# A change to a kernel

A Trainium2 kernel in raw Bass for eight cores. Each change is traced through the code before it is run; then its result is given, and at the end why.

## The inputs

From the reference program:

~~~python
kernel_name = 'mk_seq_preln_d1_jaxref_2048_c44570'
def setup_inputs(seed: int = 0):
    np.random.seed(seed)
    _w = jnp.asarray
    def _L0_attn_setup():
        import jax, jax.numpy as jnp
        import numpy as np
        B, T, D_MODEL = (4, 2048, 2048)
        NUM_HEADS, HEAD_SIZE = (16, 128)
        MODEL_SIZE = 2048
        key = jax.random.key(seed)
        ks = jax.random.split(key, 9)
        s = 0.02 / np.sqrt(D_MODEL)
        so = 0.02 / np.sqrt(NUM_HEADS * HEAD_SIZE)
        return {'query': jax.random.normal(ks[0], (B, T, D_MODEL), jnp.float32), 'w_q': jax.random.normal(ks[1], (D_MODEL, NUM_HEADS * HEAD_SIZE), jnp.float32) * s, 'b_q': jnp.zeros((NUM_HEADS * HEAD_SIZE,), jnp.float32), 'w_k': jax.random.normal(ks[2], (D_MODEL, NUM_HEADS * HEAD_SIZE), jnp.float32) * s, 'b_k': jnp.zeros((NUM_HEADS * HEAD_SIZE,), jnp.float32), 'w_v': jax.random.normal(ks[3], (D_MODEL, NUM_HEADS * HEAD_SIZE), jnp.float32) * s, 'b_v': jnp.zeros((NUM_HEADS * HEAD_SIZE,), jnp.float32), 'w_o': jax.random.normal(ks[4], (NUM_HEADS * HEAD_SIZE, MODEL_SIZE), jnp.float32) * so, 'b_o': jnp.zeros((MODEL_SIZE,), jnp.float32)}
    _L0_attn_in = _L0_attn_setup()
    def _L0_ffn_setup():
        import jax, jax.numpy as jnp
        import numpy as np
        B, S, D, H = (4, 2048, 2048, 8192)
        def fwht(x):
            orig_shape = x.shape
            n = orig_shape[-1]
            x = x.reshape(-1, n)
            h = 1
            while h < n:
                xb = x.reshape(-1, n // (2 * h), 2, h)
                a = xb[:, :, 0, :]
                b = xb[:, :, 1, :]
                x = jnp.stack([a + b, a - b], axis=2).reshape(-1, n)
                h *= 2
            scale = jnp.asarray(1.0 / np.sqrt(n), dtype=x.dtype)
            return (x * scale).reshape(orig_shape)
        key = jax.random.key(seed)
        kx, k1, k2, k3 = jax.random.split(key, 4)
        x = jax.random.normal(kx, (B, S, D), dtype=jnp.float32)
        W1 = jax.random.normal(k1, (H, D), dtype=jnp.float32) * (1.0 / np.sqrt(D))
        W2 = jax.random.normal(k2, (D, H), dtype=jnp.float32) * (1.0 / np.sqrt(H))
        W3 = jax.random.normal(k3, (H, D), dtype=jnp.float32) * (1.0 / np.sqrt(D))
        return {'x': x, 'W1': W1, 'W2': W2, 'W3': W3}
    _L0_ffn_in = _L0_ffn_setup()
    _d = {
        "L0_attn_query": _L0_attn_in["query"],
        "L0_attn_w_q": _L0_attn_in["w_q"],
        "L0_attn_b_q": _L0_attn_in["b_q"],
        "L0_attn_w_k": _L0_attn_in["w_k"],
        "L0_attn_b_k": _L0_attn_in["b_k"],
        "L0_attn_w_v": _L0_attn_in["w_v"],
        "L0_attn_b_v": _L0_attn_in["b_v"],
        "L0_attn_w_o": _L0_attn_in["w_o"],
        "L0_attn_b_o": _L0_attn_in["b_o"],
        "L0_ffn_W1": _L0_ffn_in["W1"],
        "L0_ffn_W2": _L0_ffn_in["W2"],
        "L0_ffn_W3": _L0_ffn_in["W3"],
    }
    _x0 = _d["L0_attn_query"]
    _d["L0_attn_query"] = jax.random.normal(jax.random.fold_in(jax.random.key(seed), 1), (4, 2048, 2048), dtype=_x0.dtype)
    del _x0
    return _d
~~~

## The kernel

This version passes the check below. Parts that the changes do not touch are left out, as marked.

~~~python
import contextlib
import numpy as np
import ml_dtypes
import concourse.bass as bass
import concourse.mybir as mybir
from concourse.bass_utils import run_bass_kernel_spmd
F32 = mybir.dt.float32
BF16 = mybir.dt.bfloat16
AF = mybir.ActivationFunctionType
ALU = mybir.AluOpType
D = 2048
T = 2048
TQ = 1024
NH = 16
HD = 128
HF = 8192
NDC = D // 128
NTC = T // 128
NQC = TQ // 128
NHB = HF // 128
NG = 8
SCALE = float(1.0 / np.sqrt(HD))
FW_SCALE = float(1.0 / np.sqrt(HF))
EPS = 1e-5
KB = 1024
AR_BYTES = 207 * KB
SPLIT = 60
LAG = 12
def key_cols(s):
    return 256 * (s + 1)
def fills(u):
    s = u % 8
    first = (u // 8) * 20 + (2 * s if s < 4 else 8 + 3 * (s - 4))
    return list(range(first, first + (2 if s < 4 else 3)))
def butterfly_order():
    def ready(base, size):
        if size == 1:
            return []
        h = size // 2
        return ready(base, h) + ready(base + h, h) + [(i, h, base + size - 1) for i in range(base, base + h)]
    body = [p for p in ready(0, 32) + ready(32, 32) if p[2] < SPLIT]
    late = [p[:2] for p in ready(32, 32) if p[2] >= SPLIT]
    steps, at = [], 0
    for n in range(2 * SPLIT + 2):
        now = []
        while at < len(body) and len(now) < 4 and body[at][2] <= (n - 3) // 2:
            now.append(body[at])
            at += 1
        steps.append(now)
    assert at == len(body), at
    return steps, late, [(i, 32) for i in range(32)]
def butterfly_places(pairs):
    place = list(range(NHB))
    free = NHB
    moves = []
    for i, dist in pairs:
        a, b = place[i], place[i + dist]
        moves.append((a, b, free))
        place[i], place[i + dist], free = free, a, b
    return moves, place
def ffn_sequence():
    return ([(hb, qb) for hb in range(SPLIT) for qb in range(2)] +
            [(hb, qb) for qb in range(2) for hb in range(SPLIT, NHB)])
def down_sequence():
    out = [(0, c) for c in range(LAG)]
    for c in range(LAG, 64):
        out += [(0, c), (1, c - LAG)]
    return out + [(1, c) for c in range(64 - LAG, 64)]
def build_nc():
    nc = bass.Bass("TRN2", target_bir_lowering=False)
    x_h = nc.dram_tensor("x", [T, D], F32, kind="ExternalInput").ap()
    wq_h = nc.dram_tensor("wq", [NG * 128, NDC * 256], F32, kind="ExternalInput").ap()
    wk_h = nc.dram_tensor("wk", [NG * 128, NDC * 256], F32, kind="ExternalInput").ap()
    wv_h = nc.dram_tensor("wv", [NG * 128, NDC * 256], F32, kind="ExternalInput").ap()
    wo_h = nc.dram_tensor("wo", [4 * 128, 16 * 512], F32, kind="ExternalInput").ap()
    bqkv_h = nc.dram_tensor("bqkv", [128, 48], F32, kind="ExternalInput").ap()
    bob_h = nc.dram_tensor("bob", [128, D], F32, kind="ExternalInput").ap()
    w13_h = nc.dram_tensor("w13", [NHB * 128, 2 * D], F32, kind="ExternalInput").ap()
    w2_h = nc.dram_tensor("w2", [64 * 128, 4 * 512], F32, kind="ExternalInput").ap()
    mask_h = nc.dram_tensor("maskt", [128, 256], F32, kind="ExternalInput").ap()
    h128_h = nc.dram_tensor("h128", [128, 128], BF16, kind="ExternalInput").ap()
    idb_h = nc.dram_tensor("identb", [128, 128], BF16, kind="ExternalInput").ap()
    out_h = nc.dram_tensor("out", [TQ, D], F32, kind="ExternalOutput").ap()
    x1_hbm = nc.dram_tensor("x1_spill", [TQ, D], F32, kind="Internal").ap()
    x_own = x_h.rearrange("(t w p) n -> p t w n", w=2, p=128)
    steps, late, top = butterfly_order()
    body_pairs = [p[:2] for now in steps for p in now]
    moves, place = butterfly_places(body_pairs + late + top)
    n_body = len(body_pairs)
    n_late = len(late)
    ffn_seq = ffn_sequence()
# ... lines 92 to 94 left out
    def top_done(half, i):
        if half == 0:
            return 2 * (n_body + n_late + 2 * i + 1)
        return 2 * (n_body + 2 * n_late + 32 + i + 1)
    es = contextlib.ExitStack()
    with es:
        arena = es.enter_context(nc.sbuf_tensor("arena", [128, AR_BYTES], mybir.dt.uint8))[:, :]
        psum = es.enter_context(nc.psum_tensor("pfd", [128, 4096], F32))[:, :]
        psum_bf = psum.bitcast(BF16)
        pair = [psum[:, i * 1024:(i + 1) * 1024] for i in range(4)]
        def view(off, dtype, elems):
            size = 4 if dtype == F32 else 2
            assert off + elems * size <= AR_BYTES, (off, elems)
            return arena[:, off:off + elems * size].bitcast(dtype)
        def pf(bank):
            return psum[:, bank * 512:(bank + 1) * 512]
        def pbf(bank):
            return psum_bf[:, bank * 1024:(bank + 1) * 1024]
        identb = view(0, BF16, 128)
# ... lines 114 to 121 left out
        bn6 = view(1024, F32, NQC * 4 * 6)
# ... lines 123 to 127 left out
        mv = view(2304, F32, NQC * 2)
        sd2 = view(2368, F32, NQC)
        rs2 = view(2432, F32, NQC)
        kT_g = [view(192 * KB, BF16, 2 * T), view(4 * KB, BF16, 2 * T)]
        qT_g = [view((12 + 4 * i) * KB, BF16, 2 * TQ) for i in range(2)]
        v_g = [view((20 + 8 * i) * KB, BF16, NTC * 256) for i in range(2)]
        pr = [view((36 + 4 * i) * KB, BF16, T) for i in range(3)]
        ptT = [view(48 * KB, BF16, 8 * 512), view(56 * KB, BF16, 16 * 512)]
        ptT3 = [ptT[i].rearrange("p (c q) -> p c q", q=512) for i in range(2)]
        xlnT = view(72 * KB, BF16, NDC * T)
        xlnT3 = xlnT.rearrange("p (c t) -> p c t", c=NDC)
        xlnT5 = xlnT.rearrange("p (c s w t) -> p c s w t", c=NDC, w=2, t=128)
        attnT = view(136 * KB, BF16, NDC * TQ)
        wk_s = view(168 * KB, BF16, NDC * 256)
        wq_s = view(176 * KB, BF16, NDC * 256)
        wv_s = view(184 * KB, BF16, NDC * 256)
        mask_sb = view(200 * KB, F32, 256)
        xrow = [view(at * KB, F32, D) for at in (136, 144, 152, 160, 56, 64, 4)]
        n_x = len(xrow)
        xln = pr
        bob_s = view(192 * KB, F32, D)
        x1 = view(72 * KB, F32, NQC * D)
        x1_3 = x1.rearrange("p (t n) -> p t n", t=NQC)
        wo_sv = [view((168 + 16 * i) * KB, BF16, 16 * 512) for i in range(2)]
        xln2 = [view(68 * KB, BF16, D), view(202 * KB, BF16, D)]
        xln2T = [view((4 + 16 * i) * KB, BF16, NDC * 512) for i in range(2)]
        xln2T3 = [v.rearrange("p (c t) -> p c t", c=NDC) for v in xln2T]
        w13_s = [view((36 + 8 * i) * KB, BF16, 2 * D) for i in range(4)]
        silu_sb = [view((68 + i) * KB, BF16, 512) for i in range(2)]
        slot_at = [136 + 2 * i for i in range(32)] + [72 + 2 * i for i in range(32)] + [200]
        hid = [view(at * KB, BF16, TQ) for at in slot_at]
        ring_at = [202, 4, 8, 12, 16, 36, 40, 44, 48, 52, 56, 20, 24, 28, 32]
        ring_free = [0, 124, 124, 124, 124, 125, 125, 126, 126, 127, 127, 128, 128, 128, 128]
        ring = [view(at * KB, BF16, 4 * 512) for at in ring_at]
        out_sb = [view((60 + 2 * i) * KB, F32, 512) for i in range(4)]
        n_ring = len(ring)
        def sem(name):
            return es.enter_context(nc.semaphore(name))
        d_ident, d_const = sem("d_ident"), sem("d_const")
        d_x = [sem(f"d_x{i}") for i in range(n_x)]
        d_wq, d_wk, d_wv = sem("d_wq"), sem("d_wk"), sem("d_wv")
        d_wo = [sem(f"d_wo{i}") for i in range(2)]
        d_pt = [sem(f"d_pt{i}") for i in range(4)]
        d_bob, d_x1out = sem("d_bob"), sem("d_x1out")
        d_xres = [sem(f"d_xres{i}") for i in range(4)]
        d_w13 = [sem(f"d_w13_{i}") for i in range(4)]
        d_w2 = [sem(f"d_w2_{i}") for i in range(n_ring)]
        d_x1in = [sem(f"d_x1in{i}") for i in range(4)]
        d_out = [sem(f"d_out{i}") for i in range(4)]
        p_ln1, p_kq, p_v, p_qk = sem("p_ln1"), sem("p_kq"), sem("p_v"), sem("p_qk")
        p_av, p_o, p_ln2 = sem("p_av"), sem("p_o"), sem("p_ln2")
        p_gl, p_h, p_down, p_w2free = sem("p_gl"), sem("p_h"), sem("p_down"), sem("p_w2free")
        a_sd1, a_ap1, a_ev1 = sem("a_sd1"), sem("a_ap1"), sem("a_ev1")
        a_kq, a_exp = sem("a_kq"), sem("a_exp")
        a_sd2, a_ev2, a_silu, a_h = sem("a_sd2"), sem("a_ev2"), sem("a_silu"), sem("a_h")
        v_set, v_bn1, v_mv1, v_rs1, v_nb1, v_ap1 = (sem("v_set"), sem("v_bn1"), sem("v_mv1"), sem("v_rs1"),
                                                    sem("v_nb1"), sem("v_ap1"))
        v_v, v_mask, v_max, v_rl, v_scale = sem("v_v"), sem("v_mask"), sem("v_max"), sem("v_rl"), sem("v_scale")
        v_attn = sem("v_attn")
        v_x1, v_bn, v_mv, v_rs2, v_ap2 = sem("v_x1"), sem("v_bn"), sem("v_mv"), sem("v_rs2"), sem("v_ap2")
        v_hid, v_bf, v_out = sem("v_hid"), sem("v_bf"), sem("v_out")
        g_xb = sem("g_xb")
        block = es.enter_context(nc.Block())
        @block.sync
        def _(e):
            def load_x(tc):
                e.dma_start(out=xrow[tc % n_x][:, :],
                            in_=x_h[tc * 128:(tc + 1) * 128, :]).then_inc(d_x[tc % n_x], 16)
# ... lines 196 to 198 left out
                e.wait_ge(v_ap1, tc - n_x + 1)
                e.wait_ge(a_ap1, tc - n_x + 1)
                load_x(tc)
            for U in range(8 * NH):
                s, head = U % 8, U // 8
                grp = s // 4
                if U == 16 * (NG - 1) + 8:
                    e.dma_start(out=bob_s[:, :], in_=bob_h[:, :]).then_inc(d_bob, 16)
                e.wait_ge(v_scale, U + 1)
                if head > 0 and s % 4 == 0:
                    e.wait_ge(p_av, 2 * head - 1 + grp)
                e.dma_start_transpose(out=ptT3[grp][:, 0:2 * s + 2, (s % 4) * 128:(s % 4 + 1) * 128],
                                      in_=pr[U % 3][:, 0:key_cols(s)]).then_inc(d_pt[U % 4], 16)
            for t in range(NQC):
                e.wait_ge(v_x1, 24 + t + 1)
                e.dma_start(out=x1_hbm[t * 128:(t + 1) * 128, :],
                            in_=x1[:, t * D:(t + 1) * D]).then_inc(d_x1out, 16)
            e.wait_ge(d_x1out, 16 * NQC)
            e.wait_ge(p_gl, n_ffn)
            for g in range(8):
                db, half = g // 2, g % 2
                cols = slice(db * 512, (db + 1) * 512)
                for q in range(4):
                    t = half * 4 + q
# ... lines 223 to 234 left out
        def _(e):
            for g in range(NG):
# ... lines 237 to 241 left out
                if g == 1:
                    e.wait_ge(p_kq, 10)
                elif g > 1:
                    e.wait_ge(p_kq, 12 * (g - 1) + 8)
                e.dma_start(out=wk_s[:, :], in_=wk_h[rows, :]).then_inc(d_wk, 16)
# ... lines 247 to 250 left out
                e.dma_start(out=wq_s[:, :], in_=wq_h[rows, :]).then_inc(d_wq, 16)
                if g > 0:
                    e.wait_ge(p_v, 16 * g)
                    e.dma_start(out=wv_s[:, :], in_=wv_h[rows, :]).then_inc(d_wv, 16)
            e.wait_ge(p_kq, 12 * NG)
            e.dma_start(out=wo_sv[0][:, :], in_=wo_h[0:128, :]).then_inc(d_wo[0], 16)
            e.wait_ge(p_v, 16 * NG)
            for db in range(4):
                e.dma_start(out=x1_3[:, :, db * 512:(db + 1) * 512],
                            in_=x_own[:, :, 0, db * 512:(db + 1) * 512]).then_inc(d_xres[db], 16)
            e.wait_ge(d_bob, 16)
            for db in range(4):
                e.wait_ge(d_xres[db], 16)
                for t in range(NQC):
                    part = x1[:, t * D + db * 512:t * D + (db + 1) * 512]
                    e.tensor_tensor(out=part, in0=part, in1=bob_s[:, db * 512:(db + 1) * 512],
                                    op=ALU.add).then_inc(g_xb, 1)
            e.wait_ge(p_v, 16 * NG)
            e.wait_ge(g_xb, 32)
            e.dma_start(out=wo_sv[1][:, :], in_=wo_h[128:256, :]).then_inc(d_wo[1], 16)
            for db in range(2, 4):
                e.wait_ge(p_o, 8 * (db - 1))
                e.dma_start(out=wo_sv[db - 2][:, :],
                            in_=wo_h[db * 128:(db + 1) * 128, :]).then_inc(d_wo[db - 2], 16)
            e.wait_ge(p_av, 2 * NH)
            for hb in range(NHB):
                if hb >= 4:
                    e.wait_ge(p_gl, 2 * (hb - 4) + 2)
                e.dma_start(out=w13_s[hb % 4][:, :],
                            in_=w13_h[hb * 128:(hb + 1) * 128, :]).then_inc(d_w13[hb % 4], 16)
            for c in range(64):
                r = c % n_ring
                if c == 0:
                    e.wait_ge(p_ln2, NQC)
                elif c < n_ring:
                    e.wait_ge(p_gl, ring_free[r])
                elif (c - n_ring) % 16 == 15:
                    e.wait_ge(p_down, 8 * ((c - n_ring) // 16) + 8)
                else:
                    e.wait_ge(p_w2free, c - n_ring + 1 - (c - n_ring) // 16)
                e.dma_start(out=ring[r][:, :], in_=w2_h[c * 128:(c + 1) * 128, :]).then_inc(d_w2[r], 16)
        @block.tensor
        def _(e):
            def kq_part(it, n, is_k, i, dcs):
                if dcs[0] == 0:
# ... lines 296 to 298 left out
                    elif it >= 2:
                        e.wait_ge(v_v, 16 * it - 1 + n)
                    if is_k and i == 0:
                        e.wait_ge(d_wk, 16 * (it + 1))
# ... lines 303 to 315 left out
                if dcs[-1] == NDC - 1:
                    ins.then_inc(p_kq, 1)
            def v_group(it, tc, bank):
                if tc == 0:
                    e.wait_ge(d_wv, 16 * (it + 1))
                for dc in range(NDC):
                    ins = e.matmul(pf(bank)[:, 0:256], xlnT3[:, dc, tc * 128:(tc + 1) * 128],
                                   wv_s[:, dc * 256:(dc + 1) * 256],
                                   start=(dc == 0), stop=(dc == NDC - 1))
                ins.then_inc(p_v, 1)
            e.wait_ge(d_ident, 16)
            n = 0
            for j in range(NTC + 1):
                if j < NTC:
# ... lines 330 to 333 left out
                    for dc in range(NDC):
                        ins = e.transpose(pbf(2 * (j % 2) + dc // 8)[:, (dc % 8) * 128:(dc % 8 + 1) * 128],
                                          xln[j % 3][:, dc * 128:(dc + 1) * 128], identb[:, :])
                    ins.then_inc(p_ln1, 1)
                if j >= 1:
                    e.wait_ge(a_ev1, 2 * j)
                    if j >= 3:
                        e.wait_ge(v_v, j - 2)
                    v_group(0, j - 1, 6 + (j - 1) % 2)
                if j >= 1 and j % 4 == 0:
# ... lines 344 to 346 left out
                if j >= 1 and j % 8 == 0:
                    for hh in range(2):
                        kq_part(0, n, False, 2 * (j // 8 - 1) + hh, range(NDC))
                        n += 1
            def fill(it, f):
                if f < 24:
                    n, part = f // 2, f % 2
                    kq_part(it, n, n < 8, n if n < 8 else n - 8, range(8 * part, 8 * part + 8))
                else:
                    tc = f - 24
                    if tc < 2:
                        e.wait_ge(a_kq, 12 * it + 11 + tc)
                    else:
                        e.wait_ge(v_v, 16 * it + tc - 1)
                    v_group(it, tc, 4 + tc % 2)
            def logits(U):
                s, head = U % 8, U // 8
                g, hh = head // 2, head % 2
                if U % 16 == 0:
                    e.wait_ge(a_kq, 12 * (g + 1))
                if s == 0 or s >= 4:
                    if U > 0:
                        e.wait_ge(a_exp, U)
                elif U > 1:
                    e.wait_ge(a_exp, U - 1)
                base = 1024 * (s % 2) if s < 4 else 0
                for lo in range(0, key_cols(s), 512):
                    hi = min(lo + 512, key_cols(s))
                    ins = e.matmul(psum[:, base + lo:base + hi],
                                   qT_g[g % 2][:, hh * TQ + s * 128:hh * TQ + (s + 1) * 128],
                                   kT_g[g % 2][:, hh * T + lo:hh * T + hi], start=True, stop=True)
                ins.then_inc(p_qk, 1)
            def weighted_values(head, grp):
                g, hh = head // 2, head % 2
                for k in range(4):
                    e.wait_ge(d_pt[k], 16 * (2 * head + grp + 1))
                e.wait_ge(v_v, 16 * (g + 1))
                if 2 * head + grp > 0:
                    e.wait_ge(v_attn, 2 * head + grp)
                last = 8 * grp + 7
                for c in range(last + 1):
                    lo = 128 * max(0, c // 2 - 4 * grp)
                    ins = e.matmul(pf(7)[:, lo:512],
                                   v_g[g % 2][:, c * 256 + hh * 128:c * 256 + (hh + 1) * 128],
                                   ptT[grp][:, c * 512 + lo:(c + 1) * 512],
                                   start=(c == 0), stop=(c == last))
                ins.then_inc(p_av, 1)
            for U in range(8 * NH):
                s, it = U % 8, U // 16 + 1
                units = fills(U % 16) if it < NG else []
                logits(U)
                for f in units[0:2]:
                    fill(it, f)
                if s == 6:
                    weighted_values(U // 8, 0)
                if U > 2 and s == 2:
                    weighted_values(U // 8 - 1, 1)
                for f in units[2:]:
                    fill(it, f)
            weighted_values(NH - 1, 1)
            e.wait_ge(v_attn, 2 * NH)
            def ln2_transposes(t):
                e.wait_ge(v_ap2, t + 1)
                if t >= 2:
                    e.wait_ge(a_ev2, 2 * (t - 1))
                for dc in range(NDC):
                    ins = e.transpose(pbf(4 + 2 * (t % 2) + dc // 8)[:, (dc % 8) * 128:(dc % 8 + 1) * 128],
                                      xln2[t % 2][:, dc * 128:(dc + 1) * 128], identb[:, :])
                ins.then_inc(p_ln2, 1)
            for db in range(4):
                e.wait_ge(d_wo[db % 2], 16 * (db // 2 + 1))
                for t in range(NQC):
                    n = db * 8 + t
                    if n >= 4:
                        e.wait_ge(v_x1, n - 3)
                    for hc in range(16):
                        ins = e.matmul(pf(n % 4), attnT[:, hc * TQ + t * 128:hc * TQ + (t + 1) * 128],
                                       wo_sv[db % 2][:, hc * 512:(hc + 1) * 512],
                                       start=(hc == 0), stop=(hc == 15))
                    ins.then_inc(p_o, 1)
                    if db == 3 and t >= 2:
                        ln2_transposes(t - 2)
            def hadamard(k, slot, lo, hi):
                if k >= 2:
                    e.wait_ge(a_h, k - 1)
                for h in range(lo, hi):
                    ins = e.matmul(pf(4 + 2 * (k % 2) + h - lo), h128_s[:, :],
                                   hid[slot][:, h * 512:(h + 1) * 512], start=True, stop=True)
                ins.then_inc(p_h, 1)
            e.wait_ge(v_x1, 32)
            for n, (hb, qb) in enumerate(ffn_seq):
                if qb == 0:
                    e.wait_ge(d_w13[hb % 4], 16 * (hb // 4 + 1))
# ... lines 440 to 446 left out
                for dc in range(NDC):
# ... lines 448 to 450 left out
                    ins = e.matmul(pf(2 * (n % 2) + 1), w[:, D + dc * 128:D + (dc + 1) * 128], rhs,
                                   start=(dc == 0), stop=(dc == NDC - 1))
                ins.then_inc(p_gl, 1)
                if n == 0:
                    ln2_transposes(6)
# ... lines 456 to 467 left out
            for half, c in down_seq:
# ... lines 469 to 472 left out
                if db == 0:
                    e.wait_ge(v_bf, top_done(half, 2 * part + 1))
                if half == 1 and c == 0:
                    e.wait_ge(a_h, 2 * NHB - SPLIT)
                for q in range(4):
# ... lines 478 to 484 left out
                    if part == 15:
                        ins.then_inc(p_down, 1)
                if half == 1 and part < 15:
                    ins.then_inc(p_w2free, 1)
        @block.scalar
        def _(e):
            def kq_evict(it, n, is_k, i):
                b, hh = i // 2, i % 2
                head = 2 * it + hh
                e.wait_ge(p_kq, 12 * it + n + 1)
                if it >= 2 and n == 0:
                    e.wait_ge(p_qk, 16 * (it - 1))
                if is_k:
                    e.activation(out=kT_g[it % 2][:, hh * T + b * 512:hh * T + (b + 1) * 512], in_=pf(4 + n % 2),
                                 func=AF.Identity, bias=bk_s[:, head:head + 1]).then_inc(a_kq, 1)
                else:
                    e.activation(out=qT_g[it % 2][:, hh * TQ + b * 512:hh * TQ + (b + 1) * 512], in_=pf(4 + n % 2),
                                 func=AF.Identity, bias=bqs_s[:, head:head + 1], scale=SCALE).then_inc(a_kq, 1)
# ... lines 503 to 537 left out
            def fill_evict(it, f):
                if f < 24 and f % 2 == 1:
                    n = f // 2
                    kq_evict(it, n, n < 8, n if n < 8 else n - 8)
            for U in range(8 * NH):
# ... lines 543 to 550 left out
                e.activation(out=pr[U % 3][:, 0:key_cols(s)], in_=psum[:, base:base + key_cols(s)], func=AF.Exp,
                             bias=nmax[:, U % 4:U % 4 + 1], accum_out=lsum[:, U % 4:U % 4 + 1]).then_inc(a_exp, 1)
                for f in units[1:]:
                    fill_evict(it, f)
            def ln2_evict(t):
                e.wait_ge(p_ln2, t + 1)
                if t == 0:
                    e.wait_ge(g_xb, 32)
                for part in range(2):
                    e.activation(out=xln2T3[t // 4][:, part * 8:(part + 1) * 8, (t % 4) * 128:(t % 4 + 1) * 128],
                                 in_=pbf(4 + 2 * (t % 2) + part).rearrange("p (c t) -> p c t", c=8),
                                 func=AF.Copy).then_inc(a_ev2, 1)
            for t in range(NQC):
                e.wait_ge(v_mv, t + 1)
                e.activation(out=sd2[:, t:t + 1], in_=mv[:, 2 * t + 1:2 * t + 2],
                             func=AF.Sqrt, bias=eps_col[:, :]).then_inc(a_sd2, 1)
                if t >= 2:
                    ln2_evict(t - 2)
            def hadamard_evict(k, slot, lo, hi):
                e.wait_ge(p_h, k + 1)
                e.activation(out=hid[slot][:, lo * 512:hi * 512],
                             in_=pair[2 + k % 2][:, 0:(hi - lo) * 512],
                             func=AF.Identity, scale=FW_SCALE).then_inc(a_h, 1)
            for n, (hb, qb) in enumerate(ffn_seq):
# ... lines 575 to 577 left out
                if n == 0:
                    e.wait_ge(p_ln2, NQC - 1)
                e.activation(out=silu_sb[n % 2][:, :], in_=pf(2 * (n % 2)), func=AF.Silu).then_inc(a_silu, 1)
                if n == 0:
                    ln2_evict(6)
# ... lines 583 to 591 left out
        def _(e):
            e.memset(eps_col[:, :], EPS).then_inc(v_set, 1)
            for i in range(NTC + 4):
                if i < NTC:
                    e.wait_ge(d_x[i % n_x], 16 * (i // n_x + 1))
                    for q in range(4):
                        at = (i % 2) * 24 + q * 6
                        e.bn_stats(bn1[:, at:at + 6], xrow[i % n_x][:, q * 512:(q + 1) * 512]).then_inc(v_bn1, 1)
                    e.wait_ge(v_bn1, 4 * i + 4)
                    e.bn_aggr(mv1[:, 2 * i:2 * i + 2], bn1[:, (i % 2) * 24:(i % 2 + 1) * 24]).then_inc(v_mv1, 1)
                if 1 <= i <= NTC:
                    t = i - 1
# ... lines 604 to 617 left out
                if i >= 4:
                    t = i - 4
                    e.wait_ge(p_v, t + 1)
                    e.tensor_copy(v_g[0][:, t * 256:(t + 1) * 256], pf(6 + t % 2)[:, 0:256]).then_inc(v_v, 1)
            def v_evict(it, f):
                if f >= 24:
                    tc = f - 24
                    e.wait_ge(p_v, 16 * it + tc + 1)
                    if tc == 0 and it >= 2:
                        e.wait_ge(p_av, 4 * (it - 1))
                    e.tensor_copy(v_g[it % 2][:, tc * 256:(tc + 1) * 256], pf(4 + tc % 2)[:, 0:256]).then_inc(v_v, 1)
            def attention_out(head, grp):
                e.wait_ge(p_av, 2 * head + grp + 1)
                e.tensor_scalar(out=attnT[:, head * TQ + grp * 512:head * TQ + (grp + 1) * 512], in0=pf(7),
                                scalar1=bv_s[:, head:head + 1], scalar2=None, op0=ALU.add).then_inc(v_attn, 1)
            for U in range(8 * NH):
                s, it = U % 8, U // 16 + 1
                units = fills(U % 16) if it < NG else []
                col = slice(U % 4, U % 4 + 1)
                base = 1024 * (s % 2) if s < 4 else 0
                last = psum[:, base + key_cols(s) - 256:base + key_cols(s)]
                e.wait_ge(p_qk, U + 1)
                e.tensor_tensor(out=last, in0=last, in1=mask_sb[:, :], op=ALU.add).then_inc(v_mask, 1)
                e.wait_ge(v_mask, U + 1)
                e.tensor_reduce(nmax[:, col], psum[:, base:base + key_cols(s)], axis=mybir.AxisListType.X,
                                op=ALU.max, negate=True).then_inc(v_max, 1)
                for f in units[0:2]:
                    v_evict(it, f)
                e.wait_ge(a_exp, U + 1)
                e.reciprocal(rl[:, col], lsum[:, col]).then_inc(v_rl, 1)
                e.wait_ge(v_rl, U + 1)
                probs = pr[U % 3][:, 0:key_cols(s)]
                e.tensor_scalar(out=probs, in0=probs, scalar1=rl[:, col], scalar2=None,
                                op0=ALU.mult).then_inc(v_scale, 1)
                if s == 6:
                    attention_out(U // 8, 0)
                if U > 2 and s == 2:
                    attention_out(U // 8 - 1, 1)
                for f in units[2:]:
                    v_evict(it, f)
            attention_out(NH - 1, 1)
            def ln2_apply(t):
                e.wait_ge(a_sd2, t + 1)
                e.reciprocal(rs2[:, t:t + 1], sd2[:, t:t + 1]).then_inc(v_rs2, 1)
                if t >= 2:
                    e.wait_ge(p_ln2, t - 1)
                e.wait_ge(v_rs2, t + 1)
                e.tensor_scalar(out=xln2[t % 2][:, :], in0=x1[:, t * D:(t + 1) * D],
                                scalar1=mv[:, 2 * t:2 * t + 1], scalar2=rs2[:, t:t + 1],
                                op0=ALU.subtract, op1=ALU.mult).then_inc(v_ap2, 1)
            for db in range(4):
                for t in range(NQC):
                    n = db * 8 + t
                    part = x1[:, t * D + db * 512:t * D + (db + 1) * 512]
                    e.wait_ge(p_o, n + 1)
                    e.wait_ge(g_xb, n + 1)
                    e.tensor_tensor(out=part, in0=part, in1=pf(n % 4), op=ALU.add).then_inc(v_x1, 1)
                    e.wait_ge(v_x1, n + 1)
                    e.bn_stats(bn6[:, (t * 4 + db) * 6:(t * 4 + db + 1) * 6], part).then_inc(v_bn, 1)
                    if db == 3:
                        e.wait_ge(v_bn, n + 1)
                        e.bn_aggr(mv[:, 2 * t:2 * t + 2], bn6[:, t * 24:(t + 1) * 24]).then_inc(v_mv, 1)
                        if t >= 1:
                            ln2_apply(t - 1)
            ln2_apply(7)
            def product(n):
                hb, qb = ffn_seq[n]
                e.wait_ge(a_silu, n + 1)
                if n == 0:
                    e.wait_ge(d_x1out, 16 * NQC)
                e.tensor_tensor(out=hid[hb][:, qb * 512:(qb + 1) * 512], in0=silu_sb[n % 2][:, :],
                                in1=pf(2 * (n % 2) + 1), op=ALU.mult).then_inc(v_hid, 1)
            def butterfly(move, done, lo, hi):
                a, b, f = moves[move]
                if done > 0:
                    e.wait_ge(v_bf, 2 * done)
                e.tensor_tensor(out=hid[f][:, lo:hi], in0=hid[a][:, lo:hi], in1=hid[b][:, lo:hi],
                                op=ALU.add).then_inc(v_bf, 1)
                e.tensor_tensor(out=hid[a][:, lo:hi], in0=hid[a][:, lo:hi], in1=hid[b][:, lo:hi],
                                op=ALU.subtract).then_inc(v_bf, 1)
# ... lines 698 to 727 left out
            for g in range(8):
                half = g % 2
                for q in range(4):
                    e.wait_ge(p_down, 4 * g + q + 1)
                    e.wait_ge(d_x1in[q], 16 * (g + 1))
                    e.tensor_tensor(out=out_sb[q][:, :], in0=out_sb[q][:, :], in1=pf(4 * half + q),
                                    op=ALU.add).then_inc(v_out, 1)
    return nc
_NC_CACHE = None
def _get_nc():
    global _NC_CACHE
    if _NC_CACHE is None:
        _NC_CACHE = build_nc()
    return _NC_CACHE
def _hadamard(n):
    h = np.array([[1.0]], dtype=np.float32)
    while h.shape[0] < n:
        h = np.block([[h, h], [h, -h]])
    return h.astype(np.float32)
# ... lines 747 to 785 left out
def kernel(**inputs):
    in_maps = prep_in_maps(**inputs)
    nc = _get_nc()
    res = run_bass_kernel_spmd(nc, in_maps, core_ids=list(range(8)))
    out = np.empty((4, T, D), dtype=np.float32)
    for c in range(8):
        b, half = c // 2, c % 2
        out[b].reshape(8, 2, 128, D)[:, half] = res.results[c]["out"].reshape(8, 128, D)
    return out
~~~

## The check

Each version is built for the chip and then run in the instruction-level simulator with its race detector on. The run must end, and the outputs must be finite and agree with the reference within bounds. A version can fail by a data race, a semaphore race, a deadlock, NaN or inf, wrong values, a read of memory that it has not written, or a refusal by the build. The simulator fills memory that was never written with NaN and refuses most reads of bytes that still belong to an earlier tile.

## Change 1, to the kernel above

~~~diff
--- before.py
+++ after.py
@@ -32,6 +32,15 @@
     s = u % 8
     first = (u // 8) * 20 + (2 * s if s < 4 else 8 + 3 * (s - 4))
     return list(range(first, first + (2 if s < 4 else 3)))
+def partial_units(u):
+    each = (0, 1, 2, 2, 2, 3, 3, 3)
+    first = 16 * (u // 8) + sum(each[:u % 8])
+    return list(range(first, first + each[u % 8]))
+def projection_order():
+    out = []
+    for t in range(NQC):
+        out += [(2, t), (0, t), (1, t)]
+    return out + [(3, t) for t in range(NQC)]
 def butterfly_order():
     def ready(base, size):
         if size == 1:
@@ -82,6 +91,8 @@
     idb_h = nc.dram_tensor("identb", [128, 128], BF16, kind="ExternalInput").ap()
     out_h = nc.dram_tensor("out", [TQ, D], F32, kind="ExternalOutput").ap()
     x1_hbm = nc.dram_tensor("x1_spill", [TQ, D], F32, kind="Internal").ap()
+    wo_tail_src = wo_h.rearrange("(d p) n -> p d n", p=128)
+    out_order = projection_order()
     x_own = x_h.rearrange("(t w p) n -> p t w n", w=2, p=128)
     steps, late, top = butterfly_order()
     body_pairs = [p[:2] for now in steps for p in now]
@@ -145,7 +156,8 @@
         xrow = [view(at * KB, F32, D) for at in (136, 144, 152, 160, 56, 64, 4)]
         n_x = len(xrow)
         xln = pr
-        bob_s = view(192 * KB, F32, D)
+        bob_s = [view(202 * KB, F32, 1024), view(20 * KB, F32, 1024)]
+        wo_tail = view(12 * KB, BF16, 2 * 2 * 512)
         x1 = view(72 * KB, F32, NQC * D)
         x1_3 = x1.rearrange("p (t n) -> p t n", t=NQC)
         wo_sv = [view((168 + 16 * i) * KB, BF16, 16 * 512) for i in range(2)]
@@ -168,13 +180,15 @@
         d_wq, d_wk, d_wv = sem("d_wq"), sem("d_wk"), sem("d_wv")
         d_wo = [sem(f"d_wo{i}") for i in range(2)]
         d_pt = [sem(f"d_pt{i}") for i in range(4)]
-        d_bob, d_x1out = sem("d_bob"), sem("d_x1out")
-        d_xres = [sem(f"d_xres{i}") for i in range(4)]
+        d_bob, d_x1out = [sem(f"d_bob{i}") for i in range(2)], sem("d_x1out")
+        d_wotail = sem("d_wotail")
+        d_xres = [sem(f"d_xres{i}") for i in range(8)]
         d_w13 = [sem(f"d_w13_{i}") for i in range(4)]
         d_w2 = [sem(f"d_w2_{i}") for i in range(n_ring)]
         d_x1in = [sem(f"d_x1in{i}") for i in range(4)]
         d_out = [sem(f"d_out{i}") for i in range(4)]
         p_ln1, p_kq, p_v, p_qk = sem("p_ln1"), sem("p_kq"), sem("p_v"), sem("p_qk")
+        p_part = sem("p_part")
         p_av, p_o, p_ln2 = sem("p_av"), sem("p_o"), sem("p_ln2")
         p_gl, p_h, p_down, p_w2free = sem("p_gl"), sem("p_h"), sem("p_down"), sem("p_w2free")
         a_sd1, a_ap1, a_ev1 = sem("a_sd1"), sem("a_ap1"), sem("a_ev1")
@@ -183,7 +197,7 @@
         v_set, v_bn1, v_mv1, v_rs1, v_nb1, v_ap1 = (sem("v_set"), sem("v_bn1"), sem("v_mv1"), sem("v_rs1"),
                                                     sem("v_nb1"), sem("v_ap1"))
         v_v, v_mask, v_max, v_rl, v_scale = sem("v_v"), sem("v_mask"), sem("v_max"), sem("v_rl"), sem("v_scale")
-        v_attn = sem("v_attn")
+        v_attn, v_part = sem("v_attn"), sem("v_part")
         v_x1, v_bn, v_mv, v_rs2, v_ap2 = sem("v_x1"), sem("v_bn"), sem("v_mv"), sem("v_rs2"), sem("v_ap2")
         v_hid, v_bf, v_out = sem("v_hid"), sem("v_bf"), sem("v_out")
         g_xb = sem("g_xb")
@@ -202,8 +216,8 @@
             for U in range(8 * NH):
                 s, head = U % 8, U // 8
                 grp = s // 4
-                if U == 16 * (NG - 1) + 8:
-                    e.dma_start(out=bob_s[:, :], in_=bob_h[:, :]).then_inc(d_bob, 16)
+                if U == 16 * (NG - 1) - 8:
+                    e.dma_start(out=bob_s[0][:, :], in_=bob_h[:, 0:1024]).then_inc(d_bob[0], 16)
                 e.wait_ge(v_scale, U + 1)
                 if head > 0 and s % 4 == 0:
                     e.wait_ge(p_av, 2 * head - 1 + grp)
@@ -254,24 +268,43 @@
                     e.dma_start(out=wv_s[:, :], in_=wv_h[rows, :]).then_inc(d_wv, 16)
             e.wait_ge(p_kq, 12 * NG)
             e.dma_start(out=wo_sv[0][:, :], in_=wo_h[0:128, :]).then_inc(d_wo[0], 16)
-            e.wait_ge(p_v, 16 * NG)
-            for db in range(4):
-                e.dma_start(out=x1_3[:, :, db * 512:(db + 1) * 512],
-                            in_=x_own[:, :, 0, db * 512:(db + 1) * 512]).then_inc(d_xres[db], 16)
-            e.wait_ge(d_bob, 16)
-            for db in range(4):
-                e.wait_ge(d_xres[db], 16)
-                for t in range(NQC):
+            e.wait_ge(p_qk, 16 * (NG - 1))
+            e.dma_start(out=wo_tail.rearrange("p (d n) -> p d n", d=2),
+                        in_=wo_tail_src[:, 0:2, 14 * 512:16 * 512]).then_inc(d_wotail, 16)
+            def load_own(k, db, t0, t1):
+                e.dma_start(out=x1_3[:, t0:t1, db * 512:(db + 1) * 512],
+                            in_=x_own[:, t0:t1, 0, db * 512:(db + 1) * 512]).then_inc(d_xres[k], 16)
+            def add_bias(db, t0, t1):
+                for t in range(t0, t1):
                     part = x1[:, t * D + db * 512:t * D + (db + 1) * 512]
-                    e.tensor_tensor(out=part, in0=part, in1=bob_s[:, db * 512:(db + 1) * 512],
+                    e.tensor_tensor(out=part, in0=part, in1=bob_s[db // 2][:, (db % 2) * 512:(db % 2 + 1) * 512],
                                     op=ALU.add).then_inc(g_xb, 1)
             e.wait_ge(p_v, 16 * NG)
-            e.wait_ge(g_xb, 32)
+            for k in range(4):
+                load_own(k, 0, 2 * k, 2 * k + 2)
             e.dma_start(out=wo_sv[1][:, :], in_=wo_h[128:256, :]).then_inc(d_wo[1], 16)
+            for k in range(2):
+                load_own(4 + k, 1, 4 * k, 4 * k + 4)
+            e.wait_ge(d_bob[0], 16)
+            for k in range(4):
+                e.wait_ge(d_xres[k], 16)
+                add_bias(0, 2 * k, 2 * k + 2)
+            e.wait_ge(p_av, 4 * (NG - 1))
+            e.dma_start(out=bob_s[1][:, :], in_=bob_h[:, 1024:2048]).then_inc(d_bob[1], 16)
+            for k in range(2):
+                e.wait_ge(d_xres[4 + k], 16)
+                add_bias(1, 4 * k, 4 * k + 4)
+            e.wait_ge(p_part, 8)
+            e.dma_start(out=wo_sv[0][:, :], in_=wo_h[256:384, :]).then_inc(d_wo[0], 16)
             for db in range(2, 4):
-                e.wait_ge(p_o, 8 * (db - 1))
-                e.dma_start(out=wo_sv[db - 2][:, :],
-                            in_=wo_h[db * 128:(db + 1) * 128, :]).then_inc(d_wo[db - 2], 16)
+                load_own(4 + db, db, 0, NQC)
+            e.wait_ge(d_bob[1], 16)
+            e.wait_ge(d_xres[6], 16)
+            add_bias(2, 0, NQC)
+            e.wait_ge(p_part, 16)
+            e.dma_start(out=wo_sv[1][:, :], in_=wo_h[384:512, :]).then_inc(d_wo[1], 16)
+            e.wait_ge(d_xres[7], 16)
+            add_bias(3, 0, NQC)
             e.wait_ge(p_av, 2 * NH)
             for hb in range(NHB):
                 if hb >= 4:
@@ -391,20 +424,71 @@
                                    ptT[grp][:, c * 512 + lo:(c + 1) * 512],
                                    start=(c == 0), stop=(c == last))
                 ins.then_inc(p_av, 1)
+            def partial(f):
+                n = f // 2
+                db, t = n // 8, n % 8
+                if f % 2 == 0:
+                    if n == 0:
+                        e.wait_ge(v_attn, 4 * (NG - 1) - 1)
+                    if n == 4:
+                        e.wait_ge(v_attn, 4 * (NG - 1))
+                    if t == 0:
+                        e.wait_ge(d_wo[db], 16)
+                    if n < 2:
+                        e.wait_ge(v_v, 16 * NG - 1 + n)
+                    else:
+                        e.wait_ge(v_part, n - 1)
+                for hc in range(7 * (f % 2), 7 * (f % 2) + 7):
+                    ins = e.matmul(pf(4 + n % 2), attnT[:, hc * TQ + t * 128:hc * TQ + (t + 1) * 128],
+                                   wo_sv[db][:, hc * 512:(hc + 1) * 512], start=(hc == 0), stop=(hc == 13))
+                if f % 2 == 1:
+                    ins.then_inc(p_part, 1)
+            def fill_any(U, f):
+                if U // 16 + 1 < NG:
+                    fill(U // 16 + 1, f)
+                else:
+                    partial(f)
             for U in range(8 * NH):
-                s, it = U % 8, U // 16 + 1
-                units = fills(U % 16) if it < NG else []
+                s = U % 8
+                units = fills(U % 16) if U // 16 + 1 < NG else partial_units(U % 16)
                 logits(U)
                 for f in units[0:2]:
-                    fill(it, f)
+                    fill_any(U, f)
                 if s == 6:
                     weighted_values(U // 8, 0)
                 if U > 2 and s == 2:
                     weighted_values(U // 8 - 1, 1)
                 for f in units[2:]:
-                    fill(it, f)
+                    fill_any(U, f)
+            def project(m):
+                db, t = out_order[m]
+                if m == 0:
+                    e.wait_ge(d_wo[0], 32)
+                    e.wait_ge(d_wotail, 16)
+                    e.wait_ge(v_attn, 2 * NH - 1)
+                if m == 12:
+                    e.wait_ge(v_attn, 2 * NH)
+                if m == 24:
+                    e.wait_ge(d_wo[1], 32)
+                    e.wait_ge(a_exp, 8 * NH)
+                if m < 2:
+                    e.wait_ge(v_part, 15 + m)
+                elif 3 <= m < 24:
+                    e.wait_ge(v_x1, m - 2)
+                elif m >= 28:
+                    e.wait_ge(v_x1, m - 3)
+                bank = 4 + m % 3 if m < 24 else m % 4
+                for hc in range(0 if db >= 2 else 14, 16):
+                    if db >= 2:
+                        rhs = wo_sv[db - 2][:, hc * 512:(hc + 1) * 512]
+                    else:
+                        rhs = wo_tail[:, (2 * db + hc - 14) * 512:(2 * db + hc - 13) * 512]
+                    ins = e.matmul(pf(bank), attnT[:, hc * TQ + t * 128:hc * TQ + (t + 1) * 128], rhs,
+                                   start=(hc == (0 if db >= 2 else 14)), stop=(hc == 15))
+                ins.then_inc(p_o, 1)
+            for m in range(9):
+                project(m)
             weighted_values(NH - 1, 1)
-            e.wait_ge(v_attn, 2 * NH)
             def ln2_transposes(t):
                 e.wait_ge(v_ap2, t + 1)
                 if t >= 2:
@@ -413,19 +497,10 @@
                     ins = e.transpose(pbf(4 + 2 * (t % 2) + dc // 8)[:, (dc % 8) * 128:(dc % 8 + 1) * 128],
                                       xln2[t % 2][:, dc * 128:(dc + 1) * 128], identb[:, :])
                 ins.then_inc(p_ln2, 1)
-            for db in range(4):
-                e.wait_ge(d_wo[db % 2], 16 * (db // 2 + 1))
-                for t in range(NQC):
-                    n = db * 8 + t
-                    if n >= 4:
-                        e.wait_ge(v_x1, n - 3)
-                    for hc in range(16):
-                        ins = e.matmul(pf(n % 4), attnT[:, hc * TQ + t * 128:hc * TQ + (t + 1) * 128],
-                                       wo_sv[db % 2][:, hc * 512:(hc + 1) * 512],
-                                       start=(hc == 0), stop=(hc == 15))
-                    ins.then_inc(p_o, 1)
-                    if db == 3 and t >= 2:
-                        ln2_transposes(t - 2)
+            for m in range(9, 32):
+                project(m)
+                if m >= 26:
+                    ln2_transposes(m - 26)
             def hadamard(k, slot, lo, hi):
                 if k >= 2:
                     e.wait_ge(a_h, k - 1)
@@ -630,9 +705,22 @@
                 e.wait_ge(p_av, 2 * head + grp + 1)
                 e.tensor_scalar(out=attnT[:, head * TQ + grp * 512:head * TQ + (grp + 1) * 512], in0=pf(7),
                                 scalar1=bv_s[:, head:head + 1], scalar2=None, op0=ALU.add).then_inc(v_attn, 1)
+            def partial_out(f):
+                if f % 2 == 1:
+                    n = f // 2
+                    db, t = n // 8, n % 8
+                    part = x1[:, t * D + db * 512:t * D + (db + 1) * 512]
+                    e.wait_ge(p_part, n + 1)
+                    e.wait_ge(g_xb, n + 1)
+                    e.tensor_tensor(out=part, in0=part, in1=pf(4 + n % 2), op=ALU.add).then_inc(v_part, 1)
+            def evict_any(U, f):
+                if U // 16 + 1 < NG:
+                    v_evict(U // 16 + 1, f)
+                else:
+                    partial_out(f)
             for U in range(8 * NH):
-                s, it = U % 8, U // 16 + 1
-                units = fills(U % 16) if it < NG else []
+                s = U % 8
+                units = fills(U % 16) if U // 16 + 1 < NG else partial_units(U % 16)
                 col = slice(U % 4, U % 4 + 1)
                 base = 1024 * (s % 2) if s < 4 else 0
                 last = psum[:, base + key_cols(s) - 256:base + key_cols(s)]
@@ -642,7 +730,7 @@
                 e.tensor_reduce(nmax[:, col], psum[:, base:base + key_cols(s)], axis=mybir.AxisListType.X,
                                 op=ALU.max, negate=True).then_inc(v_max, 1)
                 for f in units[0:2]:
-                    v_evict(it, f)
+                    evict_any(U, f)
                 e.wait_ge(a_exp, U + 1)
                 e.reciprocal(rl[:, col], lsum[:, col]).then_inc(v_rl, 1)
                 e.wait_ge(v_rl, U + 1)
@@ -654,8 +742,7 @@
                 if U > 2 and s == 2:
                     attention_out(U // 8 - 1, 1)
                 for f in units[2:]:
-                    v_evict(it, f)
-            attention_out(NH - 1, 1)
+                    evict_any(U, f)
             def ln2_apply(t):
                 e.wait_ge(a_sd2, t + 1)
                 e.reciprocal(rs2[:, t:t + 1], sd2[:, t:t + 1]).then_inc(v_rs2, 1)
@@ -665,20 +752,23 @@
                 e.tensor_scalar(out=xln2[t % 2][:, :], in0=x1[:, t * D:(t + 1) * D],
                                 scalar1=mv[:, 2 * t:2 * t + 1], scalar2=rs2[:, t:t + 1],
                                 op0=ALU.subtract, op1=ALU.mult).then_inc(v_ap2, 1)
-            for db in range(4):
-                for t in range(NQC):
-                    n = db * 8 + t
-                    part = x1[:, t * D + db * 512:t * D + (db + 1) * 512]
-                    e.wait_ge(p_o, n + 1)
-                    e.wait_ge(g_xb, n + 1)
-                    e.tensor_tensor(out=part, in0=part, in1=pf(n % 4), op=ALU.add).then_inc(v_x1, 1)
-                    e.wait_ge(v_x1, n + 1)
-                    e.bn_stats(bn6[:, (t * 4 + db) * 6:(t * 4 + db + 1) * 6], part).then_inc(v_bn, 1)
-                    if db == 3:
-                        e.wait_ge(v_bn, n + 1)
-                        e.bn_aggr(mv[:, 2 * t:2 * t + 2], bn6[:, t * 24:(t + 1) * 24]).then_inc(v_mv, 1)
-                        if t >= 1:
-                            ln2_apply(t - 1)
+            for m, (db, t) in enumerate(out_order):
+                if m == 9:
+                    attention_out(NH - 1, 1)
+                part = x1[:, t * D + db * 512:t * D + (db + 1) * 512]
+                e.wait_ge(p_o, m + 1)
+                if db >= 2:
+                    e.wait_ge(g_xb, db * 8 + t + 1)
+                else:
+                    e.wait_ge(v_part, db * 8 + t + 1)
+                e.tensor_tensor(out=part, in0=part, in1=pf(4 + m % 3 if m < 24 else m % 4), op=ALU.add).then_inc(v_x1, 1)
+                e.wait_ge(v_x1, m + 1)
+                e.bn_stats(bn6[:, (t * 4 + db) * 6:(t * 4 + db + 1) * 6], part).then_inc(v_bn, 1)
+                if db == 3:
+                    e.wait_ge(v_bn, m + 1)
+                    e.bn_aggr(mv[:, 2 * t:2 * t + 2], bn6[:, t * 24:(t + 1) * 24]).then_inc(v_mv, 1)
+                    if t >= 1:
+                        ln2_apply(t - 1)
             ln2_apply(7)
             def product(n):
                 hb, qb = ffn_seq[n]
~~~

### Trace

1. Hunks in order.
 - `partial_units`, `projection_order`, `wo_tail_src` and `out_order` are new helpers.
 - `bob_s` becomes two 4 KiB halves at 202 and 20 KiB. `wo_tail` is 4 KiB at 12 KiB.
 - Semaphores: `d_bob` x2, `d_wotail`, `d_xres` x8, `p_part`, `v_part`.
 - Sync: bias half 0 is loaded at U=104.
 - GpSimd queue: wo, residual and bias loads are reordered, with `add_bias` per db.
 - PE: `partial` units (banks 4, 5) run in the last group, `project` uses banks 4-6 then 0-3, and `weighted_values(NH - 1, 1)` moves after `project(8)`.
 - Vector: `partial_out`, `evict_any`, and the residual loop in `out_order`.
 - kq_part is partly left out and prep_in_maps wholly; the wo layout is taken from how the passing code indexed it.

2. Unit schedule. `each` sums to 16. U=113 gives [0], 114 [1,2], 115 [3,4], 116 [5,6], 117 [7,8,9], 118 [10,11,12], 119 [13,14,15]; U=120 is empty and U=127 gives [29,30,31]. So n=0..15, db 0 then db 1, each n an even half (heads 0-6, start) and an odd half (heads 7-13, stop). Only logits (banks 0-3) and weighted values (bank 7) come between the halves, so no clear of `has_written` bits hits bank 4 or 5; the Trainium skill's page on PSUM confines that clear to one bank.

3. Does `wo_tail` at 12-16 KiB overwrite live `qT_g[0]`? Groups 0, 2, 4, 6 use it. Group 6's logits are U=96..111, and the DMA follows `e.wait_ge(p_qk, 16 * (NG - 1))` = 112. Group 7 uses `qT_g[1]` at 16-20. Shapes: source [128, 2, 1024], destination [128, 2, 1024]. The fp32-to-bf16 cast is issued from GpSimd, where the Trainium skill's DMA page puts casts. The read index `2 * db + hc - 14` is 0..3, matching d-major order. PE waits `d_wotail` 16 at m=0.

4. The later overwrite of 12-16 is by `xln2T[0]`, written by `ln2_evict(0)` after `p_ln2` 1. Those transposes come after `project(26)`, and the last tail read is m=23. Matmuls complete in program order per the Trainium skill's TensorE page. Closed.

5. `bob_s[1]` at 20-24 KiB is the lower half of `v_g[0]`. Its last readers are heads 12 and 13; `e.wait_ge(p_av, 4 * (NG - 1))` = 28 covers all 14 heads. Group 7 uses `v_g[1]` at 28-36. `xln2T[1]` at 20-36 is written after `e.wait_ge(g_xb, 32)`, so every bias read is over.

6. `bob_s[0]` at 202-206 lies above `mask_sb` (200-201) and inside 207. The other printed tiles there are `xln2[1]` and `ring[0]`. `ln2_apply(1)` follows vector waits on `g_xb` of at least 25, while half 0 is last read at count 16. Closed.

7. wo slots. `wo_sv[0]` (168-184) covers wk and wq: `p_kq` 96. `wo_sv[1]` (184-200) covers wv and `kT_g[0]`: `p_v` 128 and the earlier `p_qk` 112 on the same queue. Reloads wait `p_part` 8 and 16, the last reads of db 0 and db 1 from those slots. PE has met `d_wo[db]` 16 before those counts, so the reload cannot satisfy the first wait; `project` waits 32.

8. Residual loads into x1 (72-136) overwrite xlnT. `p_v` 128 is incremented by the last V group, after every kq read in PE order. Each piece has its own `d_xres` index: 0-3, 4-5, then 6 and 7. `g_xb` reaches 8, 16, 24, 32 in db order, and `partial_out` waits n+1, hence the matching part.

9. Are head values ready for `partial`? `v_attn` 27 means head 13 group 0, enough for t=0..3; n=4 waits 28. For db 1 the same counts already hold. The tail at m=0 waits 31 (head 15 group 0); m=0..11 have t=0..3, and m=12 waits 32. Correct.

10. Banks 4 and 5. n=0 waits `v_v` 127, the copy of tc=14 from bank 4; n=1 waits 128, tc=15 from bank 5. n=2 waits `v_part` 1, and so on. m=0 waits `v_part` 15 (n=14, bank 4), m=1 waits 16 (n=15, bank 5). m=2 is the first user of bank 6 since the prologue, whose `v_v` counts are long passed. m=3 waits `v_x1` 1, the bank's prior m=0; m=23 waits 21, covering m=20. Vector reads `4 + m % 3`, the same bank.

11. Banks 0-3 at m=24: `a_exp` 128 closes the last probabilities, whose mask and max preceded it. m=28 waits `v_x1` 25, covering m=24. `ln2_transposes(0)` uses banks 4 and 5 after `v_ap2` 1, which vector reaches only after adding m=25, so m=21..23 are evacuated. `ln2_transposes(1)` uses 6 and 7; `attention_out(15,1)` is earlier in vector order at m=9.

12. Can the queues lock? At U=114 vector waits `p_part` 1 and `g_xb` 1; PE issues f=1 before `weighted_values(13,1)`, and GpSimd adds db 0 before its `p_av` 28 wait. At U=117 f=8 needs `v_part` 3, from f=5 at U=116, and `v_attn` 28 from U=114. At U=118 f=12 needs `v_part` 5, from f=9 late in vector's U=117. `g_xb` 9 needs only `p_av` 28 and its loads; `g_xb` 17 needs `p_part` 8 and 25 needs 16, both produced before the projection.

13. Tail: PE runs m=0..8, then the last weighted values, then m=9 (needs `v_x1` 7). Vector does m=0..8, then waits `p_av` 32. The orders match. PE's `ln2_transposes(0)` after m=26 needs vector only through m=25 and the scalar `a_sd2` 1, from `v_mv` 1 at m=24. No cycle.

14. Consumers of counts: the spill waits `v_x1` 24+t+1, which is (3,t), after the other columns of that t. `bn_aggr` waits `v_bn` m+1, covering all four db entries of that t. xln2[0] (68-72) overlaps `ptT[1]`, read out by `p_av` 32, which vector waits at m=9; the w13 loads keep the same wait. Sums: x + bias + heads 0-13 + heads 14-15 for db 0 and 1; all 16 heads for db 2 and 3.

15. Semaphores rise by eight from about 92, under the 256 on the core, of which some are reserved. The riskiest access is the `bob_s[1]` load into `v_g[0]` during attention; `e.wait_ge(p_av, 4 * (NG - 1))` closes it. No fault was found, so a pass is forecast, with remaining doubt in the left-out lines.

Verdict before the run: it passes the check (chance of passing: 88 in 100).

### Result

The version passed the check. It also gave the right result on a Trainium2 chip.

## Why change 1 passed

A near version deadlocked:

~~~text
DeadlockException: Deadlock detected!
simulate(): machine quiescent with 5 timeline(s) still parked — deadlock:
  Core 0: DVE waits for PE, PE waits for DVE.
  Core 0: DVE is stuck at I-16192 (EventSemaphore, just before kernel.py:726): p_qk (Sem160) is 114 and must be >= 115. PE I-5922 (Matmult, kernel.py:408) would add 1, but comes 12 instructions after I-5910, where PE is stuck; 13 more instructions would add to it.
  Core 0: PE is stuck at I-5910 (EventSemaphore, just before kernel.py:440): v_attn (Sem189) is 27 and must be >= 28. DVE I-16204 (TensorScalarPtr, kernel.py:704) would add 1, but comes 12 instructions after I-16192, where DVE is stuck; 4 more instructions would add to it.
[cut]
~~~

From that version to this one:

~~~diff
--- before.py
+++ after.py
@@ -429,5 +429,7 @@
                 db, t = n // 8, n % 8
                 if f % 2 == 0:
-                    if f == 0:
+                    if n == 0:
+                        e.wait_ge(v_attn, 4 * (NG - 1) - 1)
+                    if n == 4:
                         e.wait_ge(v_attn, 4 * (NG - 1))
                     if t == 0:
~~~

The sharpest risk was where the partial projections start. They fill PE in the last head pair, while PE and Vector still depend on each other for every query block. Rule, from the code and confirmed by the message: a PE wait must not need a Vector instruction that itself comes after logits PE has yet to issue.

`attention_out(13, 1)` makes `v_attn` 28, and Vector issues it in U=114, after `e.wait_ge(p_qk, U + 1)`, that is 115. PE meets unit 0 in U=113, after logits 113 has brought `p_qk` to 114.

The near version waited for 28 under `if f == 0`. The message shows exactly that: `p_qk` stuck at 114 of 115 on DVE, `v_attn` at 27 of 28 on PE.

The passing version waits at n=0 for `4 * (NG - 1) - 1` = 27, which Vector makes in U=110. That is enough: 27 covers group 0 of head 13, hence t=0..3, all that n=0..3 read. At n=4 (unit 8, U=117) the wait is 28. By then PE has issued logits 114 and `weighted_values(13, 1)`, so Vector can reach it.

The run on the chip also gave the right result.

The trace in hindsight. The forecast was right. Steps 9 and 12 decided it together: step 9 shows that count 27 serves t=0..3 and 28 starts at n=4, and step 12 places the wait for 28 at U=117 and its source at U=114, the margin that the near version lacked.

Recounted: 92 semaphores plus eight, the unit lists of U=113 to U=119, `v_v` 127 and 128, and m=23 waiting for 21.

Step 15 calls the `bob_s[1]` load the riskiest access. That is a real hazard, closed by `p_av` 28, but the near version broke elsewhere. Step 8's order of K and Q reads rests partly on left-out lines of `kq_part`; the pass settles that doubt for the simulator.

To carry over. When filler work with a cross-engine wait is moved into an interleaved PE and Vector loop, find the trip in which the other engine makes that count, and check that PE has already issued everything that trip needs; wait only for the part the unit reads.
